# A change to a kernel

A Trainium2 kernel in raw Bass. Each change is traced through the code before it is run; then its result is given, and at the end why.

## The inputs

From the reference program:

~~~python
kernel_name = 'mk_conv_preact_d2_conv_nchw32_ba6612'
_drawn_inputs = setup_inputs
def setup_inputs(seed: int = 0):
    np.random.seed(seed)
    _w = jnp.asarray
    def _rec_inputs():
        import jax
        import jax.numpy as jnp
        _gk = jax.random.key(seed)
        x = -0.0001546 + 1 * jax.random.normal(jax.random.fold_in(_gk, 1), (8, 32, 512, 512), jnp.float32)
        return x
    x = _rec_inputs()
    def _L0_conv_setup():
        import jax, jax.numpy as jnp
        import numpy as np
        from jax import lax
        S_X = 0.05
        S_W = 0.01
        S_OUT = 0.1
        QMIN, QMAX = (-128.0, 127.0)
        N, C_IN, H, W = (16, 32, 512, 512)
        C_OUT, KH, KW = (32, 3, 3)
        def _quantize(v, scale):
            return jnp.clip(jnp.round(v / scale), QMIN, QMAX)
        key = jax.random.key(seed)
        kx, kw, kb = jax.random.split(key, 3)
        x = jax.random.normal(kx, (N, C_IN, H, W), dtype=jnp.float32)
        weight = jax.random.normal(kw, (C_OUT, C_IN, KH, KW), dtype=jnp.float32) * 0.02
        bias = jax.random.normal(kb, (C_OUT,), dtype=jnp.float32) * 0.1
        return {'x': x, 'weight': weight, 'bias': bias}
    _L0_conv_all = _L0_conv_setup()
    _L0_conv_in = {k: v for k, v in _L0_conv_all.items() if k in ('weight', 'bias', )}
    del _L0_conv_all
    def _L1_conv_setup():
        import jax, jax.numpy as jnp
        import numpy as np
        K = 5
        def _adaptive_pool_matrix(size: int, k: int) -> jnp.ndarray:
            P = np.zeros((k, size), np.float32)
            for i in range(k):
                s = i * size // k
                e = -(-(i + 1) * size // k)
                P[i, s:e] = 1.0 / (e - s)
            return jnp.asarray(P)
        key = jax.random.key(seed)
        k1, k2, k3 = jax.random.split(key, 3)
        B, Cin, Cout, H, W = (8, 32, 32, 256, 256)
        x = jax.random.normal(k1, (B, Cin, H, W), jnp.float32)
        conv_w = jax.random.normal(k2, (Cout, Cin), jnp.float32) * (1.0 / np.sqrt(Cin))
        conv_b = jax.random.normal(k3, (Cout,), jnp.float32) * 0.01
        return {'x': x, 'conv_w': conv_w, 'conv_b': conv_b}
    _L1_conv_all = _L1_conv_setup()
    _L1_conv_in = {k: v for k, v in _L1_conv_all.items() if k in ('conv_w', 'conv_b', )}
    del _L1_conv_all
    return {
        "x": x,
        "L0_conv_weight": _L0_conv_in["weight"],
        "L0_conv_bias": _L0_conv_in["bias"],
        "L1_conv_conv_w": _L1_conv_in["conv_w"],
        "L1_conv_conv_b": _L1_conv_in["conv_b"],
    }
def setup_inputs(seed=0):
    import zlib
    import numpy as np
    out = dict(_drawn_inputs(seed))
    spreads = {}
    factors = {}
    for name, (base, spread) in spreads.items():
        noise = np.random.default_rng([zlib.crc32(name.encode()), seed]).standard_normal(out[name].shape)
        drawn = base * np.exp(spread * noise) if base else spread * noise
        out[name] = jnp.asarray(drawn.astype(out[name].dtype))
    for name, factor in factors.items():
        out[name] = (out[name] * factor).astype(out[name].dtype)
    return out
~~~

## The kernel

This version passes the check below. Parts that the changes do not touch are left out, as marked.

~~~python
from contextlib import ExitStack
import concourse.bass as bass
from concourse import mybir
ALU = mybir.AluOpType
ACT = mybir.ActivationFunctionType
AX = mybir.AxisListType
F32 = mybir.dt.float32
F16 = mybir.dt.float16
BF16 = mybir.dt.bfloat16
I8 = mybir.dt.int8
P = 128
C = 32
H = W = 512
Q = P // C
GROUP = 2
NBINS = 5
S_X, S_W, S_OUT = 0.05, 0.01, 0.1
EPS = 1e-5
JB = 8
B_CHUNKS = H // 4 // JB
X_SLOTS = 8
# ... lines 22 to 25 left out
ROWS_IN, ROWS_OUT = 61, 57
BLOCKS = -(-H // ROWS_OUT)
PR = 64
MAIN, EDGE = 2 * ROWS_IN, 2 * ROWS_IN + 1
HW2 = W // 2
FP = HW2 + 2
STEPS = 8
XR_SLOTS = 4
FS = 64.0
NSHIFT = 6
TROW = 2 * NSHIFT * PR
SPLIT = 48
PAIRS_PART = 8
Z_SLOTS = 3
def edges(i):
    return i * H // NBINS, -(-(i + 1) * H // NBINS)
SHARED = [edges(i + 1)[0] for i in range(NBINS - 1)]
# ... lines 43 to 45 left out
J_SEGS = []
# ... lines 47 to 50 left out
NSEG = len(J_SEGS)
# ... lines 52 to 64 left out
def bins_of(r, seg):
    t = J_SEGS[seg][0]
    assert all(bins_of_row(QH * r + t) == bins_of_row(QH * r + u) for u in range(*J_SEGS[seg]))
    return bins_of_row(QH * r + t)
# ... lines 69 to 74 left out
def weights_and_masks(nc, ctx, k, w0, b0, w1, b1):
    def tmp(name, shape, dt):
        return ctx.enter_context(nc.sbuf_tensor(name, shape, dt))
# ... lines 78 to 86 left out
    chain = ctx.enter_context(nc.semaphore("weights_chain"))
    with nc.Block() as block:
        @block.sync
        def _(sp):
            for r in range(Q):
                rows = slice(C * r, C * r + C)
                sp.dma_start(k.w1t[rows, :], w1.rearrange("o c -> c o"), allow_slow_non_contiguous=True).then_inc(loaded, 16)
                sp.dma_start(k.b0col[r::Q, :], b0.rearrange("(o a) -> o a", a=1)).then_inc(loaded, 16)
                sp.dma_start(k.b1col[rows, :], b1.rearrange("(o a) -> o a", a=1)).then_inc(loaded, 16)
            sp.wait_ge(zeroed, 1)
            for r in range(Q):
                sp.dma_start(w0f[r::Q, r, :, :], w0.rearrange("o c h w -> c o (h w)")).then_inc(spread, 16)
# ... lines 99 to 123 left out
        def _(act):
            act.wait_ge(loaded, 16 * (3 * Q))
            act.activation(k.q_bias[:, :], k.b0col[:, :], ACT.Identity, scale=1.0 / S_OUT).then_inc(quantised, 1)
            act.wait_ge(spread, 16 * Q)
            act.activation(w0q[:, :, :, :], w0f[:, :, :, :], ACT.Identity, scale=1.0 / S_W).then_inc(quantised, 1)
# ... lines 129 to 131 left out
            def link(ins):
                steps[0] += 1
                ins.then_inc(chain, 1)
                dve.wait_ge(chain, steps[0])
# ... lines 136 to 156 left out
START = 1
class Counted:
    def __init__(self, nc, ctx):
        self.nc, self.ctx, self.made = nc, ctx, []
    def __call__(self, name):
        s = self.ctx.enter_context(self.nc.semaphore(name))
        self.made.append(s)
        return s
    def start(self, eng):
        for s in self.made:
            eng.sem_inc(s, START)
class GroupStatistics:
    LINKS = 9
    def __init__(self, nc, ctx, k, sem, name, width, ps, turned=False):
        def tmp(n):
            return ctx.enter_context(nc.sbuf_tensor(f"{name}_{n}", [P, width], F32))
        self.k, self.ps, self.width, self.turned = k, ps, width, turned
        self.own_mean, self.mean, self.spread, self.root, self.half, self.rstd = (
            tmp(n) for n in ("own_mean", "mean", "spread", "root", "half", "rstd"))
        self.chain, self.given, self.product_done, self.var_ready, self.root_done = (
            sem(f"{name}_{n}") for n in ("chain", "given", "product_done", "var_ready", "root_done"))
    def link(self, dve, t, n, ins):
        ins.then_inc(self.chain, 1)
        dve.wait_ge(self.chain, t * self.LINKS + n + START)
    def vector_means(self, dve, t, own):
        dve.tensor_copy(self.own_mean[:, :], own[:, :, 0]).then_inc(self.given, 1)
    def vector_spread(self, dve, t, own):
        dve.wait_ge(self.product_done, t * 2 + 1 + START)
        self.link(dve, t, 1, dve.tensor_copy(self.mean[:, :], self.ps[:, 0, 0:self.width]))
        self.link(dve, t, 2, dve.tensor_tensor(self.spread[:, :], self.own_mean[:, :], self.mean[:, :], ALU.subtract))
        self.link(dve, t, 3, dve.tensor_tensor(self.spread[:, :], self.spread[:, :], self.spread[:, :], ALU.mult))
        dve.tensor_tensor(self.spread[:, :], self.spread[:, :], own[:, :, 1], ALU.add).then_inc(self.given, 1)
    def vector_variance(self, dve, t):
        dve.wait_ge(self.product_done, t * 2 + 2 + START)
        dve.tensor_scalar(self.spread[:, :], self.ps[:, 1, 0:self.width], EPS, None, ALU.add).then_inc(self.var_ready, 1)
    def vector_rstd(self, dve, t):
        dve.wait_ge(self.root_done, t + 1 + START)
        self.link(dve, t, 4, dve.reciprocal(self.half[:, :], self.root[:, :]))
        self.link(dve, t, 5, dve.tensor_tensor(self.half[:, :], self.half[:, :], self.spread[:, :], ALU.mult))
        self.link(dve, t, 6, dve.tensor_tensor(self.half[:, :], self.half[:, :], self.root[:, :], ALU.add))
        self.link(dve, t, 7, dve.tensor_scalar(self.half[:, :], self.half[:, :], 0.5, None, ALU.mult))
        self.link(dve, t, 8, dve.reciprocal(self.rstd[:, :], self.half[:, :]))
    def tensor(self, pe, t):
        for i, rhs in enumerate((self.own_mean, self.spread)):
            pe.wait_ge(self.given, t * 2 + i + 1 + START)
            if i and self.turned:
                pe.matmul(self.ps[:, 2, 0:self.width], self.k.turned_group[:, :], self.own_mean[:, :], start=True, stop=True)
            group = self.k.turned_group if i and self.turned else self.k.same_group
            pe.matmul(self.ps[:, i, 0:self.width], group[:, :], rhs[:, :], start=True, stop=True).then_inc(self.product_done, 1)
    def scalar(self, act, t):
        act.wait_ge(self.var_ready, t + 1 + START)
        act.activation(self.root[:, :], self.spread[:, :], ACT.Sqrt).then_inc(self.root_done, 1)
def quantised_conv(nc, nb, k, x, x1, own, sums):
    with ExitStack() as ctx:
        def sb(name, shape, dt):
            return ctx.enter_context(nc.sbuf_tensor(name, shape, dt))
        sem = Counted(nc, ctx)
        N = B_CHUNKS
        xt = sb("b_x", [P, X_SLOTS, JB, W], F32)
# ... lines 216 to 232 left out
        ps = ctx.enter_context(nc.psum_tensor("b_ps", [P, 3, 2, 512], F32))
        ps_g = ctx.enter_context(nc.psum_tensor("b_ps_g", [P, 2, 512], F32))
# ... lines 235 to 250 left out
        chain = sem("b_chain")
        all_taken = sem("b_all_taken")
        aggregated = sem("b_aggregated")
        gs = GroupStatistics(nc, ctx, k, sem, "b_gs", 1, ps_g)
# ... lines 255 to 261 left out
        x1v = x1.rearrange("b c (r n j) w -> b n (c r) j w", j=JB, r=Q)
# ... lines 263 to 285 left out
        block = ctx.enter_context(nc.Block())
# ... lines 287 to 369 left out
        def _(pe):
            def body(b, more):
                for n in range(N):
                    for i in range(G):
# ... lines 374 to 383 left out
                        for j in range(2):
# ... lines 385 to 389 left out
                            for y in (1, 0, 2):
                                for d in range(3):
                                    last = pe.matmul(ps[:, g % 3, j, :], k.w0main[:, y, d, :, :].rearrange("p o r -> p (o r)"),
# ... lines 393 to 401 left out
        def _(dve):
# ... lines 403 to 409 left out
            def take(tile, n, j0, rows):
                for j in range(rows):
                    last = dve.bn_stats(st_x[:, n * JB + j0 + j, :], tile[:, j, :])
# ... lines 413 to 424 left out
            def body(b, more):
                tail = [0]
                def link(ins):
                    tail[0] += 1
                    ins.then_inc(chain, 1)
                    dve.wait_ge(chain, b * TAIL + tail[0] + START)
                for n in range(N):
                    s = n % X_SLOTS
                    for m in TAKEN[n] if more else ():
                        if m < RESIDENT:
                            dve.wait_ge(x_loaded[m], loads_at(b + 1, m) + START)
                            last = take(xt[:, m, :, :], m, 0, JB)
# ... lines 437 to 445 left out
                    for h in range(2):
                        g = 2 * n + h
                        dve.wait_ge(out_rounded, b * (G * N) + 2 * g + 2 + START)
                        rows = xt[:, s, 4 * h:4 * h + 4, :]
# ... lines 450 to 461 left out
                    for i in range(0, NBINS - 1, 2):
                        lo, step = SHARED[i], SHARED[i + 1] - SHARED[i]
                        last = dve.tensor_copy(cols[:, i:i + 2, n * JB:(n + 1) * JB],
# ... lines 465 to 481 left out
            for i, n in enumerate([*range(AHEAD, N), *range(AHEAD)]):
                dve.wait_ge(x_loaded[n % X_SLOTS], LOAD * (i // X_SLOTS + 1) + START)
                last = take(xt[:, n % X_SLOTS, :, :], n, 0, JB).then_inc(first_read, 1)
# ... lines 485 to 492 left out
        @block.gpsimd
        def _(pool):
            def body(b):
                for n in range(N):
                    s = n % X_SLOTS
                    pool.wait_ge(measured, b * N + n + 1 + START)
                    pool.dma_start(x1v[b, n, :, :, :], xt[:, s, :, :]).then_inc(x1_stored[s], 16)
            for s in range(X_SLOTS):
                pool.dma_start(starter[0:1, s:s + 1], x[0, 0, 0:1, 0:1]).then_inc(x1_stored[s], 16)
            with pool.Fori(0, nb) as b:
# ... lines 503 to 679 stand in the diff
            return ctx.enter_context(nc.sbuf_tensor(name, shape, dt))
        self.xt = sb("c_x", [P, 2, ROWS_IN, P], F32)
        self.z = sb("c_z", [P, Z_SLOTS, 2, PAIRS_PART, P], F16)
        self.feat = sb("c_feat", [P, 2, 2, C, FP], F16)
        self.starter = sb("c_starter", [P, XR_SLOTS], F32)
        self.x1_loaded = [ctx.enter_context(nc.semaphore(f"c_x1_loaded{i}")) for i in range(2)]
        self.stored = [ctx.enter_context(nc.semaphore(f"c_stored{i}")) for i in range(XR_SLOTS)]
def rows_in(i):
    return (2 if i == 0 else 0), min(ROWS_IN, H + 2 - ROWS_OUT * i)
def load_block(eng, buffers, slot, x1, i):
    lo, hi = rows_in(i)
# ... lines 691 to 708 stand in the diff
        zh_done, zl_done = sem("c_zh_done"), sem("c_zl_done")
        conv_done, fh_done, fl_done = sem("c_conv_done"), sem("c_fh_done"), sem("c_fl_done")
        band_done, even_out, odd_out = sem("c_band_done"), sem("c_even_out"), sem("c_odd_out")
        begun = sem("c_begun")
        N = BLOCKS
        TILES = N * STEPS
        assert TILES % XR_SLOTS == 0
        last_rows = H - ROWS_OUT * (N - 1)
        def rows_out(i):
            return min(ROWS_OUT, H - ROWS_OUT * i)
        def xr_rows(m, lo, hi):
            base = PR * (m % XR_SLOTS % 2)
            return xr[base + lo:base + hi, m % XR_SLOTS // 2, :, :]
        x1v = out.rearrange("b c h (q w) -> b q c h w", q=Q)
# ... lines 723 to 726 left out
        def own(j):
# ... lines 728 to 758 left out
        block = ctx.enter_context(nc.Block())
        @block.sync
        def _(sp):
            def load_last_edge(p, e):
                sp.dma_start(tt[EDGE:EDGE + 1, :, :, :, :].rearrange("k o t w m -> k o (t w m)"),
                             bias_d[2:3, e::2, :, :][:, p, :, :]).then_inc(edge_loaded, 16)
            def group(p, e, j, pointwise, banded):
                if not banded:
                    for g in range(4):
                        load_table(sp, p, e, g)
                for s in range(STEPS):
                    if s == 6 and pointwise and (j + 2 < N or another(p, e)):
                        load_x1(sp, p, e, j + 2)
                    if banded and j == 3 and s == 2:
# ... lines 773 to 781 stand in the diff
                    return
                if pointwise:
                    pool.wait_ge(x1_loaded[x_slot(e, j)], loads_of(p, e, j))
                for s in range(STEPS):
                    m = STEPS * (j - 1) + s
                    n, r0 = rows_out(j - 1), ROWS_OUT * (j - 1)
                    pool.wait_ge(odd_out, count(p, e, TILES, m + 1) + START)
                    pool.wait_ge(even_out, count(p, e, TILES, m + 1) + START)
                    for lo, hi in ((0, SPLIT), (SPLIT, n)):
                        pool.dma_start(out[e::2][p, 4 * s:4 * s + 4, r0 + lo:r0 + hi, :].rearrange("c h w -> h c w"),
                                       xr_rows(m, lo, hi), accum_op=ALU.add).then_inc(stored[m % XR_SLOTS], 16)
# ... lines 793 to 799 left out
        def scale_of(e, j):
            col = (e + j // N) % 2
# ... lines 802 to 809 left out
        def wait_slot(eng, p, e, m):
            eng.wait_ge(stored[m % XR_SLOTS], count(p, e, TILES // XR_SLOTS * 32, m // XR_SLOTS * 32) + 16)
        @block.scalar
        def _(act):
            def high(p, e, j, part):
                act.wait_ge(x1_loaded[x_slot(e, j)], loads_of(p, e, j))
                if j in (0, N - 1, N) and part == 0:
                    act.wait_ge(zero_rows, count(p, e, 2, 2 if j == N - 1 else 3 if j == N else 1) + START)
                if (e, j) != (0, 0) or part >= Z_SLOTS:
                    act.wait_ge(conv_done, count(p, e, TILES, STEPS * j + part - Z_SLOTS + 1) + START)
                act.activation(split_part(0, j, part), positions(e, j, part), ACT.Identity, scale=scale_of(e, j)).then_inc(zh_done, 1)
            def group(p, e, j, pointwise, banded):
# ... lines 822 to 827 stand in the diff
                    if pointwise:
                        act.wait_ge(conv_done, count(p, e, TILES, STEPS * j + s + 1) + START)
                        dst = feat[0:MAIN, (e * N + j) % 2, 0, :, 1:FP - 1].rearrange("p o (q j) -> p o q j", q=Q)[:, :, :, 8 * s:8 * s + 8]
                        act.activation(dst, cps[0:MAIN, s % 2, :, :].rearrange("p j (q o) -> p o q j", q=Q), ACT.Identity).then_inc(fh_done, 1)
                        nxt = ahead(p, e, j, s + 3)
                        if nxt is not None:
# ... lines 834 to 839 stand in the diff
                        act.activation(res, conv, ACT.Identity, scale=1.0 / FS).then_inc(odd_out, 1)
# ... lines 841 to 846 stand in the diff
            def low(p, e, j, part):
                dve.wait_ge(zh_done, count(p, e, STEPS * N, STEPS * j + part + 1) + START)
                dve.scalar_tensor_tensor(split_part(1, j, part), positions(e, j, part), scale_of(e, j), split_part(0, j, part),
# ... lines 850 to 857 stand in the diff
                    if pointwise and s == 3 and j == N - 2:
                        dve.wait_ge(zl_done, count(p, e, STEPS * N, STEPS * (N - 2)) + START)
                        dve.memset(xt[:, x_slot(e, N - 1), rows_in(N - 1)[1]:, :], 0.0).then_inc(zero_rows, 1)
                    if pointwise and s == 3 and j == N - 1 and another(p, e):
                        dve.wait_ge(zl_done, count(p, e, STEPS * N, STEPS * (N - 1)) + START)
                        dve.memset(xt[:, x_slot(e, N), 0:2, :], 0.0)
                        dve.tensor_copy(scale_of(e, N), rstd[:, e + 1::2][:, bass.ds(p, 1)]).then_inc(zero_rows, 1)
                    if pointwise:
                        nxt = ahead(p, e, j, s + 2)
                        if nxt is not None:
                            low(p, e, *nxt)
                        dve.wait_ge(fh_done, count(p, e, TILES, STEPS * j + s + 1) + START)
                        hi, lo = (feat[0:MAIN, (e * N + j) % 2, t, :, 1:FP - 1].rearrange("p o (q j) -> p o q j", q=Q)[:, :, :, 8 * s:8 * s + 8]
# ... lines 871 to 883 stand in the diff
            wh = k.wh[:, :, :].rearrange("p q o -> p (q o)")
            wl = k.wl[:, :, :].rearrange("p q o -> p (q o)")
            def pointwise(p, e, j, s):
                pe.wait_ge(zl_done, count(p, e, STEPS * N, STEPS * j + s + 1) + START)
                pe.wait_ge(fl_done, count(p, e, TILES, max(0, STEPS * j + s - 1)) + START)
                for c in range(8):
                    zh, zl = (z[:, (STEPS * j + s) % Z_SLOTS, t, c, :] for t in range(2))
# ... lines 891 to 893 left out
                    last = pe.matmul(dst, zl, wh, start=False, stop=True)
                last.then_inc(conv_done, 1)
            def banded(p, e, i, s):
                rows = EDGE + 1 if i in (0, N - 1) else MAIN + 1
# ... lines 898 to 904 left out
                pe.wait_ge(odd_out, count(p, e, TILES, max(0, STEPS * i + s - 1)) + START)
                for o in range(4 * s, 4 * s + 4):
                    n = 0
                    for d in range(3):
                        for tp, fp in ((0, 0), (0, 1), (1, 0)):
                            last = pe.matmul(tps[:, s % 2, o % 4, :], tt[0:rows, o, tp, 2 * d:2 * d + 2, :].rearrange("k w m -> k (w m)"), feat[0:rows, (e * N + i) % 2, fp, o, d:d + HW2],
                                             start=(n == 0), stop=(n == 8))
                            n += 1
                last.then_inc(band_done, 1)
            def group(p, e, j, do_pointwise, do_banded):
                for s in range(STEPS):
                    if do_pointwise:
# ... lines 917 to 922 stand in the diff
    table_d = nc.dram_tensor("table_scratch", [nb + 1, 2, C * TROW], F16).ap()
    bias_d = nc.dram_tensor("bias_scratch", [3, nb, C, 2 * 3 * 2 * PR], F16).ap()
    with ExitStack() as ctx:
        def sb(name, shape, dt):
            return ctx.enter_context(nc.sbuf_tensor(name, shape, dt))
        k = Consts()
        k.wh = sb("w1_high", [P, Q, C], F16)
        k.wl = sb("w1_low", [P, Q, C], F16)
        k.same_group = sb("same_group", [P, P], F32)
        k.same_channel = sb("same_channel", [P, P], F32)
        k.w1t = sb("w1t", [P, C], F32)
        k.b1col = sb("b1col", [P, 1], F32)
        k.quarter = sb("quarter", [P, Q], F32)
        k.inside = sb("inside", [P, 2], F32)
        k.turned_group = sb("turned_group", [P, P], F32)
        k.bin_weight = sb("bin_weight", [P, NBINS, NBINS], F32)
        own = sb("own", [P, nb, 2], F32)
        mean = sb("mean", [P, nb], F32)
        rstd = sb("rstd", [P, nb], F32)
        sums = sb("sums", [P, nb, NSEG, 2 * NBINS - 1], F32)
        with ExitStack() as first:
            def early(name, shape, dt):
                return first.enter_context(nc.sbuf_tensor(name, shape, dt))
            k.w0main = early("w0main", [P, 3, 3, C, Q], BF16)
            k.b0col = early("b0col", [P, 1], F32)
            k.q_bias = early("q_bias", [P, 1], F32)
            with ExitStack() as tmp:
                k.wf = tmp.enter_context(nc.sbuf_tensor("w1_diag", [P, Q, C], F32))
# ... lines 951 to 959 stand in the diff
    import numpy as _np
    import concourse.bacc as _bacc
    from concourse import mybir as _mybir
    from concourse.bass_utils import run_bass_kernel_spmd as _run
    nc = _bacc.Bacc("TRN2", target_bir_lowering=False, num_devices=1)
    arrays, args = {}, []
    for name in _INS:
        a = _np.ascontiguousarray(inputs[name])
        arrays[f"in_{name}_dram"] = a
        args.append(nc.dram_tensor(f"in_{name}_dram", a.shape, _mybir.dt.from_np(a.dtype), kind="ExternalInput").ap())
    for i, (shape, dtype) in enumerate(_OUTS):
        dt = _mybir.dt.from_np(_np.dtype(dtype))
        args.append(nc.dram_tensor(f"out_{i}_dram", shape, dt, kind="ExternalOutput").ap())
# ... lines 973 to 976 left out
~~~

## The check

Each version is built for the chip and then run in the instruction-level simulator with its race detector on. The run must end, and the outputs must be finite and agree with the reference within bounds. A version can fail by a data race, a semaphore race, a deadlock, NaN or inf, wrong values, a read of memory that it has not written, or a refusal by the build. The simulator fills memory that was never written with NaN and refuses most reads of bytes that still belong to an earlier tile. The race detector takes semaphore waits and drains, with what follows from them, as order. Queue order serves between TensorE's matmuls and transposes, except in the row-tile case below; on another engine it does not order a compute instruction's write after an earlier compute instruction's read, whatever the distance. It also counts as data races, when nothing orders them, two engines on one PSUM bank and 32-partition quadrant, reads included; two matmuls from different row tiles of one tiling mode into one bank and quadrant; and two Pool instructions in which different Q7 cores both read or both write the same 16 partitions, the cores being counted from each operand's start partition. A wait on an engine's compute instruction covers its earlier compute instructions. Most reads of SBUF or PSUM bytes last written under another tensor's name are refused, padding included.

## Change 1, to the kernel above

~~~diff
--- before.py
+++ after.py
@@ -503,177 +503,172 @@
                 body(b)
             for s in range(X_SLOTS):
                 pool.wait_ge(x1_stored[s], nb * 2 * STORE + 16)
-def statistics_of_x1(nc, nb, k, own, mean, rstd, buffers, x1):
-    with ExitStack() as ctx:
-        sem = Counted(nc, ctx)
-        ps = ctx.enter_context(nc.psum_tensor("s_ps", [P, 3, 512], F32))
-        gs = GroupStatistics(nc, ctx, k, sem, "s_gs", nb, ps, turned=True)
-        kept = sem("s_kept")
-        filled, edged = sem("s_filled"), sem("s_edged")
-        block = ctx.enter_context(nc.Block())
-        x1v = x1.rearrange("b c h (q w) -> b q c h w", q=Q)
-        feat, z = buffers.feat, buffers.z
-        @block.sync
-        def _(sp):
-            sem.start(sp)
-            for j in range(2):
-                load_block(sp, buffers, j, x1v[0], j)
-        @block.gpsimd
-        def _(pool):
-            for m in range(XR_SLOTS):
-                pool.dma_start(buffers.starter[0:1, m:m + 1], k.b1col[0:1, 0:1]).then_inc(buffers.stored[m], 16)
-            pool.memset(feat[96:P, 0, 0, :, :], 1.0).then_inc(filled, 1)
-            pool.memset(feat[96:P, 1, 0, :, :], 1.0).then_inc(filled, 1)
-            pool.wait_ge(filled, 4 + START)
-            pool.memset(feat[:, :, :, :, 0:1].rearrange("p a b c d -> p (a b c) d"), 0.0)
-            pool.memset(feat[:, :, :, :, FP - 1:FP].rearrange("p a b c d -> p (a b c) d"), 0.0).then_inc(edged, 1)
-            pool.wait_ge(edged, 1 + START)
-        @block.tensor
-        def _(pe):
-            gs.tensor(pe, 0)
-        @block.scalar
-        def _(act):
-            gs.scalar(act, 0)
-        @block.vector
-        def _(dve):
-            gs.vector_means(dve, 0, own)
-            for slot in range(2):
-                dve.memset(feat[96:P, slot, 1, :, :], 0.0).then_inc(filled, 1)
-            gs.vector_spread(dve, 0, own)
-            gs.vector_variance(dve, 0)
-            gs.vector_rstd(dve, 0)
-            dve.tensor_copy(rstd[:, :], gs.rstd[:, :])
-            dve.tensor_copy(mean[:, :], ps[:, 2, 0:nb]).then_inc(kept, 1)
-            for t in range(Z_SLOTS):
-                dve.memset(z[:, t, :, :, MAIN:P].rearrange("p b c d -> p (b c) d"), 0.0)
-            dve.wait_ge(kept, 1 + START)
-def filters(nc, nb, k, sums, mean, rstd, table_d, bias_d):
-    lots = -(-nb // 4)
-    with ExitStack() as ctx:
+def bin_spans():
+    out = []
+    for i in range(NBINS):
+        for r in range(Q):
+            ms = [m for m in range(NSEG) if i in bins_of(r, m)]
+            if ms:
+                assert ms == list(range(ms[0], ms[-1] + 1))
+                out.append((i, r, ms[0], ms[-1] + 1))
+    return out
+class FilterTables:
+    def __init__(self, nc, ctx, k, nb, sums, mean, rstd, table_d, bias_d, ps):
+        self.k, self.nb, self.sums, self.mean, self.rstd = k, nb, sums, mean, rstd
+        self.table_d, self.bias_d, self.ps = table_d, bias_d, ps
+        self.lots = -(-nb // 4)
+        self.spans = bin_spans()
+        self.chain, self.bins_ready, self.products, self.scaled, self.tables_ready = (
+            ctx.enter_context(nc.semaphore(n)) for n in ("f_chain", "f_bins_ready", "f_products", "f_scaled", "f_tables_ready"))
+        self.stored = [ctx.enter_context(nc.semaphore(f"f_stored{lot}")) for lot in range(self.lots)]
+        self.steps = 0
+    def bin_buffers(self, nc, ctx):
+        def sb(name, shape):
+            return ctx.enter_context(nc.sbuf_tensor(name, shape, F32))
+        nb = self.nb
+        self.part = sb("f_part", [P, len(self.spans), nb, 2 * NBINS - 1])
+        self.rows = sb("f_rows", [P, nb, NBINS, 2 * NBINS - 1])
+        self.bins = sb("f_bins", [P, nb, NBINS, NBINS])
+        self.pooled = sb("f_pooled", [P, nb, NBINS * NBINS])
+        self.mr = sb("f_mr", [P, nb])
+    def table_buffers(self, nc, ctx):
         def sb(name, shape, dt=F32):
             return ctx.enter_context(nc.sbuf_tensor(name, shape, dt))
-        def sem(name):
-            return ctx.enter_context(nc.semaphore(name))
-        rows = sb("f_rows", [P, nb, NBINS, 2 * NBINS - 1])
-        bins = sb("f_bins", [P, nb, NBINS, NBINS])
-        pooled = sb("f_pooled", [P, nb, NBINS * NBINS])
-        mr = sb("f_mr", [P, nb])
-        fl = sb("f_filter", [P, lots, 25])
-        split = sb("f_split", [P, lots, 2, 25], F16)
-        table = sb("f_table", [P, lots, 2, 2, NSHIFT, PR], F16)
-        blank = sb("f_blank", [1, PR], F16)
-        bias = sb("f_bias", [P, lots])
-        taps = sb("f_taps", [P, lots, 5, NBINS + 2])
-        coef = sb("f_coef", [P, lots, 5, 3, 2])
-        csplit = sb("f_csplit", [P, lots, 2, 5, 3, 2], F16)
-        bias_rows = sb("f_bias_rows", [P, lots, 3, 2, 3, 2, PR], F16)
-        ps = ctx.enter_context(nc.psum_tensor("f_ps", [P, 3, 512], F32))
-        chain, bins_ready, products, scaled, tables_ready, stored = (
-            sem(n) for n in ("f_chain", "f_bins_ready", "f_products", "f_scaled", "f_tables_ready", "f_stored"))
-        block = ctx.enter_context(nc.Block())
-        @block.tensor
-        def _(pe):
-            pe.wait_ge(bins_ready, 1)
-            pe.matmul(ps[:, 0, 0:nb * 25], k.same_channel[:, :], bins[:, :, :, :].rearrange("p b i l -> p (b i l)"),
-                      start=True, stop=True).then_inc(products, 1)
-            pe.wait_ge(scaled, 1)
-            for b in range(nb):
-                col, lot = C * (b % 4), b // 4
-                pe.matmul(ps[col:col + C, 1, 32 * lot:32 * lot + 25], k.w1t[0:C, :], pooled[0:C, b, :], start=True, stop=True)
-            for b in range(nb):
-                col, lot = C * (b % 4), b // 4
-                last = pe.matmul(ps[col:col + C, 2, lot:lot + 1], k.w1t[0:C, :], mr[0:C, b:b + 1], start=True, stop=True)
-            last.then_inc(products, 1)
-        @block.vector
-        def _(dve):
-            steps = [0]
-            def link(ins):
-                steps[0] += 1
-                ins.then_inc(chain, 1)
-                dve.wait_ge(chain, steps[0])
-            dve.memset(blank[:, :], 0.0)
-            link(dve.memset(table[:, :, :, :, :, :].rearrange("p a b c d e -> p (a b c d e)"), 0.0))
-            given = set()
+        lots = self.lots
+        self.table, self.bias_rows = [], []
+        for lot in range(lots):
+            if lot == 1:
+                sb("f_apart", [P, 128])
+            self.table.append(sb(f"f_table{lot}", [P, 2, 2, NSHIFT, PR], F16))
+            self.bias_rows.append(sb(f"f_bias_rows{lot}", [P, 3, 2, 3, 2, PR], F16))
+        self.fl = sb("f_filter", [P, lots, 25])
+        self.split = sb("f_split", [P, lots, 2, 25], F16)
+        self.bias = sb("f_bias", [P, lots])
+        self.taps = sb("f_taps", [P, lots, 5, NBINS + 2])
+        self.coef = sb("f_coef", [P, lots, 5, 3, 2])
+        self.csplit = sb("f_csplit", [P, lots, 2, 5, 3, 2], F16)
+        self.blank = sb("f_blank", [1, PR], F16)
+    def link(self, dve, ins):
+        self.steps += 1
+        ins.then_inc(self.chain, 1)
+        dve.wait_ge(self.chain, self.steps)
+    def tensor(self, pe):
+        k, nb, ps = self.k, self.nb, self.ps
+        pe.wait_ge(self.bins_ready, 1)
+        pe.matmul(ps[:, 0, 64:64 + nb * 25], k.same_channel[:, :], self.bins[:, :, :, :].rearrange("p b i l -> p (b i l)"),
+                  start=True, stop=True).then_inc(self.products, 1)
+        pe.wait_ge(self.scaled, 1)
+        for b in range(nb):
+            col, lot = C * (b % 4), b // 4
+            pe.matmul(ps[col:col + C, 1, 64 + 32 * lot:64 + 32 * lot + 25], k.w1t[0:C, :], self.pooled[0:C, b, :], start=True, stop=True)
+        for b in range(nb):
+            col, lot = C * (b % 4), b // 4
+            last = pe.matmul(ps[col:col + C, 2, 64 + lot:64 + lot + 1], k.w1t[0:C, :], self.mr[0:C, b:b + 1], start=True, stop=True)
+        last.then_inc(self.products, 1)
+    def vector_pooled(self, dve):
+        k, nb, sums, rows, bins, part = self.k, self.nb, self.sums, self.rows, self.bins, self.part
+        for n, (i, r, m0, m1) in enumerate(self.spans):
+            last = dve.tensor_reduce(part[:, n, :, :], sums[:, :, m0:m1, :].rearrange("p b m l -> p b l m"), axis=AX.X, op=ALU.add)
+        self.link(dve, last)
+        turns = [[n for n, t in enumerate(self.spans) if t[0] == i] for i in range(NBINS)]
+        for i in range(NBINS):
+            n = turns[i][0]
+            r = self.spans[n][1]
+            last = dve.tensor_scalar(rows[:, :, i, :], part[:, n, :, :], k.quarter[:, r:r + 1], None, ALU.mult)
+        self.link(dve, last)
+        for turn in range(1, max(len(t) for t in turns)):
             for i in range(NBINS):
-                for r in range(Q):
-                    for m in range(NSEG):
-                        if i not in bins_of(r, m):
-                            continue
-                        quarter = k.quarter[:, r:r + 1]
-                        if i not in given:
-                            link(dve.tensor_scalar(rows[:, :, i, :], sums[:, :, m, :], quarter, None, ALU.mult))
-                        else:
-                            link(dve.scalar_tensor_tensor(rows[:, :, i, :], sums[:, :, m, :], quarter,
-                                                          rows[:, :, i, :], ALU.mult, ALU.add))
-                        given.add(i)
-            link(dve.tensor_copy(bins[:, :, :, :], rows[:, :, :, 0:NBINS]))
-            link(dve.tensor_tensor(bins[:, :, :, 0:NBINS - 1], bins[:, :, :, 0:NBINS - 1], rows[:, :, :, NBINS:], ALU.add))
-            dve.tensor_tensor(bins[:, :, :, 1:NBINS], bins[:, :, :, 1:NBINS], rows[:, :, :, NBINS:], ALU.add).then_inc(bins_ready, 1)
-            dve.wait_ge(products, 1)
-            for b in range(nb):
-                link(dve.tensor_tensor(pooled[:, b, :], ps[:, 0, 25 * b:25 * b + 25],
-                                       k.bin_weight[:, :, :].rearrange("p i l -> p (i l)"), ALU.mult))
-                link(dve.tensor_scalar(pooled[:, b, :], pooled[:, b, :], mean[:, b:b + 1], rstd[:, b:b + 1],
-                                       ALU.subtract, ALU.mult))
-            dve.tensor_tensor(mr[:, :], mean[:, :], rstd[:, :], ALU.mult).then_inc(scaled, 1)
-            dve.wait_ge(products, 2)
-            for lot in range(lots):
-                n = min(4, nb - 4 * lot) * C
-                link(dve.tensor_scalar(fl[0:n, lot, :], ps[0:n, 1, 32 * lot:32 * lot + 25], FS, k.b1col[0:n, :], ALU.mult, ALU.add))
-                link(dve.tensor_copy(split[0:n, lot, 0, :], fl[0:n, lot, :]))
-                link(dve.tensor_tensor(split[0:n, lot, 1, :], fl[0:n, lot, :], split[0:n, lot, 0, :], ALU.subtract))
-                v = split[0:n, lot, :, :].rearrange("p t (k l) -> p t k l", k=NBINS)
-                for u in range(NBINS):
-                    for p_in in range(2):
-                        last = dve.tensor_copy(table[0:n, lot, p_in, :, 1 - p_in:1 - p_in + NBINS, ROWS_IN - NBINS + u],
-                                               v[:, :, NBINS - 1 - u, :])
-                link(last)
-            link(dve.memset(taps[:, :, :, :], 0.0))
-            link(dve.memset(bias_rows[:, :, :, :, :, :, :].rearrange("p a b c d e f -> p (a b c d e f)"), 0.0))
-            for lot in range(lots):
-                n = min(4, nb - 4 * lot) * C
-                link(dve.tensor_scalar(bias[0:n, lot:lot + 1], ps[0:n, 2, lot:lot + 1], -FS, k.b1col[0:n, :], ALU.mult, ALU.add))
-                link(dve.tensor_scalar(bias[0:n, lot:lot + 1], bias[0:n, lot:lot + 1], 1.0 / FS, None, ALU.mult))
-                f = fl[0:n, lot, :].rearrange("p (k l) -> p k l", k=NBINS)
-                def col(kind):
-                    return taps[0:n, lot, kind, 1:NBINS + 1]
-                link(dve.tensor_tensor(col(0), f[:, 0, :], f[:, 1, :], ALU.add))
-                link(dve.tensor_copy(col(1), col(0)))
-                for r in range(2, NBINS):
-                    link(dve.tensor_tensor(col(0), col(0), f[:, r, :], ALU.add))
-                link(dve.tensor_copy(col(2), f[:, 0, :]))
-                link(dve.tensor_copy(col(3), f[:, NBINS - 1, :]))
-                link(dve.tensor_tensor(col(4), f[:, NBINS - 2, :], f[:, NBINS - 1, :], ALU.add))
-                for p_out in range(2):
-                    lo = 1 - p_out
-                    link(dve.tensor_tensor(coef[0:n, lot, :, :, 1 - p_out], taps[0:n, lot, :, lo:lo + 5:2],
-                                           taps[0:n, lot, :, lo + 1:lo + 6:2], ALU.add))
-                link(dve.tensor_scalar(coef[0:n, lot, :, :, :], coef[0:n, lot, :, :, :], bias[0:n, lot:lot + 1], None, ALU.mult))
-                link(dve.tensor_scalar(coef[0:n, lot, 1:, :, :], coef[0:n, lot, 1:, :, :], -1.0, None, ALU.mult))
-                link(dve.tensor_copy(csplit[0:n, lot, 0, :, :, :], coef[0:n, lot, :, :, :]))
-                link(dve.tensor_tensor(csplit[0:n, lot, 1, :, :, :], coef[0:n, lot, :, :, :], csplit[0:n, lot, 0, :, :, :], ALU.subtract))
-                last_row = H - 1 - ROWS_OUT * (BLOCKS - 1)
-                for part in range(2):
-                    for kind, row, h in ((0, 0, 0), (1, 1, 0), (2, 1, 1), (3, 2, last_row - 1), (4, 2, last_row)):
-                        link(dve.tensor_copy(bias_rows[0:n, lot, row, part, :, :, h], csplit[0:n, lot, part, kind, :, :]))
-                    m = 1
-                    while m < PR:
-                        link(dve.tensor_copy(bias_rows[0:n, lot, 0, part, :, :, m:2 * m], bias_rows[0:n, lot, 0, part, :, :, 0:m]))
-                        m *= 2
-            dve.nop().then_inc(tables_ready, 1)
-        @block.sync
-        def _(sp):
-            sp.wait_ge(tables_ready, 1)
-            for lot in range(lots):
-                n = min(4, nb - 4 * lot)
-                for a in range(2):
-                    sp.dma_start(table_d[4 * lot:4 * lot + n, a, :].rearrange("b (o m) -> b o m", o=C),
-                                 table[0:n * C, lot, a, :, :, :].rearrange("p t w m -> p (t w m)")).then_inc(stored, 16)
-                for row in range(3):
-                    sp.dma_start(bias_d[row, 4 * lot:4 * lot + n, :, :].rearrange("b o m -> (b o) m"),
-                                 bias_rows[0:n * C, lot, row, :, :, :, :].rearrange("p t d e h -> p (t d e h)")).then_inc(stored, 16)
-            sp.dma_start(table_d[nb, 0:1, 0:PR], blank[:, :]).then_inc(stored, 16)
-            sp.wait_ge(stored, 16 * (5 * lots + 1))
+                if turn < len(turns[i]):
+                    n = turns[i][turn]
+                    r = self.spans[n][1]
+                    last = dve.scalar_tensor_tensor(rows[:, :, i, :], part[:, n, :, :], k.quarter[:, r:r + 1], rows[:, :, i, :],
+                                                    ALU.mult, ALU.add)
+            self.link(dve, last)
+        self.link(dve, dve.tensor_copy(bins[:, :, :, :], rows[:, :, :, 0:NBINS]))
+        self.link(dve, dve.tensor_tensor(bins[:, :, :, 0:NBINS - 1], bins[:, :, :, 0:NBINS - 1], rows[:, :, :, NBINS:], ALU.add))
+        dve.tensor_tensor(bins[:, :, :, 1:NBINS], bins[:, :, :, 1:NBINS], rows[:, :, :, NBINS:], ALU.add).then_inc(self.bins_ready, 1)
+        self.link(dve, dve.tensor_tensor(self.mr[:, :], self.mean[:, :], self.rstd[:, :], ALU.mult))
+        for lot in range(self.lots):
+            dve.memset(self.table[lot][:, :, :, :, :].rearrange("p b c d e -> p (b c d e)"), 0.0)
+        dve.memset(self.blank[:, :], 0.0)
+        dve.wait_ge(self.products, 1)
+        for b in range(nb):
+            last = dve.tensor_tensor(self.pooled[:, b, :], self.ps[:, 0, 64 + 25 * b:64 + 25 * b + 25],
+                                     k.bin_weight[:, :, :].rearrange("p i l -> p (i l)"), ALU.mult)
+        self.link(dve, last)
+        for b in range(nb):
+            last = dve.tensor_scalar(self.pooled[:, b, :], self.pooled[:, b, :], self.mean[:, b:b + 1], self.rstd[:, b:b + 1],
+                                     ALU.subtract, ALU.mult)
+        last.then_inc(self.scaled, 1)
+        self.link(dve, dve.memset(self.taps[:, :, :, :], 0.0))
+        for lot in range(self.lots):
+            last = dve.memset(self.bias_rows[lot][:, :, :, :, :, :].rearrange("p b c d e f -> p (b c d e f)"), 0.0)
+        self.link(dve, last)
+        dve.wait_ge(self.products, 2)
+        for lot in range(self.lots):
+            n = min(4, nb - 4 * lot) * C
+            dve.tensor_scalar(self.fl[0:n, lot, :], self.ps[0:n, 1, 64 + 32 * lot:64 + 32 * lot + 25], FS, k.b1col[0:n, :], ALU.mult, ALU.add)
+            last = dve.tensor_scalar(self.bias[0:n, lot:lot + 1], self.ps[0:n, 2, 64 + lot:64 + lot + 1], -FS, k.b1col[0:n, :], ALU.mult, ALU.add)
+        self.link(dve, last)
+    def vector_tables(self, dve, lot):
+        k, ps, fl, split, taps, coef, csplit = self.k, self.ps, self.fl, self.split, self.taps, self.coef, self.csplit
+        table, bias, bias_rows = self.table[lot], self.bias, self.bias_rows[lot]
+        link = self.link
+        n = min(4, self.nb - 4 * lot) * C
+        link(dve, dve.tensor_copy(split[0:n, lot, 0, :], fl[0:n, lot, :]))
+        dve.tensor_scalar(bias[0:n, lot:lot + 1], bias[0:n, lot:lot + 1], 1.0 / FS, None, ALU.mult)
+        link(dve, dve.tensor_tensor(split[0:n, lot, 1, :], fl[0:n, lot, :], split[0:n, lot, 0, :], ALU.subtract))
+        v = split[0:n, lot, :, :].rearrange("p t (k l) -> p t k l", k=NBINS)
+        for u in range(NBINS):
+            for p_in in range(2):
+                last = dve.tensor_copy(table[0:n, p_in, :, 1 - p_in:1 - p_in + NBINS, ROWS_IN - NBINS + u],
+                                       v[:, :, NBINS - 1 - u, :])
+        last.then_inc(self.tables_ready, 1)
+        f = fl[0:n, lot, :].rearrange("p (k l) -> p k l", k=NBINS)
+        def col(kind):
+            return taps[0:n, lot, kind, 1:NBINS + 1]
+        dve.tensor_copy(col(2), f[:, 0, :])
+        dve.tensor_copy(col(3), f[:, NBINS - 1, :])
+        dve.tensor_tensor(col(4), f[:, NBINS - 2, :], f[:, NBINS - 1, :], ALU.add)
+        link(dve, dve.tensor_tensor(col(1), f[:, 0, :], f[:, 1, :], ALU.add))
+        link(dve, dve.tensor_tensor(col(0), col(1), f[:, 2, :], ALU.add))
+        for r in range(3, NBINS):
+            link(dve, dve.tensor_tensor(col(0), col(0), f[:, r, :], ALU.add))
+        for p_out in range(2):
+            lo = 1 - p_out
+            last = dve.tensor_tensor(coef[0:n, lot, :, :, 1 - p_out], taps[0:n, lot, :, lo:lo + 5:2],
+                                     taps[0:n, lot, :, lo + 1:lo + 6:2], ALU.add)
+        link(dve, last)
+        link(dve, dve.tensor_scalar(coef[0:n, lot, :, :, :], coef[0:n, lot, :, :, :], bias[0:n, lot:lot + 1], None, ALU.mult))
+        link(dve, dve.tensor_scalar(coef[0:n, lot, 1:, :, :], coef[0:n, lot, 1:, :, :], -1.0, None, ALU.mult))
+        link(dve, dve.tensor_copy(csplit[0:n, lot, 0, :, :, :], coef[0:n, lot, :, :, :]))
+        link(dve, dve.tensor_tensor(csplit[0:n, lot, 1, :, :, :], coef[0:n, lot, :, :, :], csplit[0:n, lot, 0, :, :, :], ALU.subtract))
+        last_row = H - 1 - ROWS_OUT * (BLOCKS - 1)
+        for kind, row, h in ((0, 0, 0), (1, 1, 0), (2, 1, 1), (3, 2, last_row - 1), (4, 2, last_row)):
+            last = dve.tensor_copy(bias_rows[0:n, row, :, :, :, h], csplit[0:n, lot, :, kind, :, :])
+        link(dve, last)
+        m = 1
+        while m < PR:
+            last = dve.tensor_copy(bias_rows[0:n, 0, :, :, :, m:2 * m].rearrange("p t d e h -> p (t d e) h"),
+                                   bias_rows[0:n, 0, :, :, :, 0:m].rearrange("p t d e h -> p (t d e) h"))
+            m *= 2
+            if m < PR:
+                link(dve, last)
+        last.then_inc(self.tables_ready, 1)
+    def store(self, eng, lot):
+        n = min(4, self.nb - 4 * lot)
+        eng.wait_ge(self.tables_ready, 2 * lot + 1)
+        for a in range(2):
+            eng.dma_start(self.table_d[4 * lot:4 * lot + n, a, :].rearrange("b (o m) -> b o m", o=C),
+                          self.table[lot][0:n * C, a, :, :, :].rearrange("p t w m -> p (t w m)")).then_inc(self.stored[lot], 16)
+        if lot == 0:
+            eng.dma_start(self.table_d[self.nb, 0:1, 0:PR], self.blank[:, :]).then_inc(self.stored[lot], 16)
+        eng.wait_ge(self.tables_ready, 2 * lot + 2)
+        for row in range(3):
+            eng.dma_start(self.bias_d[row, 4 * lot:4 * lot + n, :, :].rearrange("b o m -> (b o) m"),
+                          self.bias_rows[lot][0:n * C, row, :, :, :, :].rearrange("p t d e h -> p (t d e h)")).then_inc(self.stored[lot], 16)
+    def wait_stored(self, eng, lot):
+        eng.wait_ge(self.stored[lot], 16 * (6 if lot == 0 else 5))
 class BlockBuffers:
     def __init__(self, nc, ctx):
         def sb(name, shape, dt):
@@ -691,18 +686,26 @@
     r0 = ROWS_OUT * i - 2
     for q in range(Q):
         eng.dma_start(buffers.xt[C * q:C * q + C, slot, lo:hi, :], x1[q, :, r0 + lo:r0 + hi, :]).then_inc(buffers.x1_loaded[slot], 16)
-def depthwise(nc, nb, k, rstd, buffers, table_d, bias_d, out):
+def depthwise(nc, nb, k, sums, own_stats, mean, rstd, buffers, table_d, bias_d, out):
     with ExitStack() as ctx:
         def sb(name, shape, dt):
             return ctx.enter_context(nc.sbuf_tensor(name, shape, dt))
         sem = Counted(nc, ctx)
         xt, z, feat = buffers.xt, buffers.z, buffers.feat
         x1_loaded, stored = buffers.x1_loaded, buffers.stored
-        tt = sb("c_tt", [P, C, 2, NSHIFT, PR], F16)
-        xr = sb("c_xr", [P, XR_SLOTS // 2, 4, W], F32)
-        rs = sb("c_rs", [P, 2], F32)
         cps = ctx.enter_context(nc.psum_tensor("c_cps", [P, 2, 8, P], F32))
         tps = ctx.enter_context(nc.psum_tensor("c_tps", [P, 2, 4, HW2], F32))
+        ps = tps[:, :, :, :].rearrange("p a c w -> p (a c w)").rearrange("p (b w) -> p b w", w=512)
+        rs = sb("c_rs", [P, 2], F32)
+        gs = GroupStatistics(nc, ctx, k, sem, "s_gs", nb, ps, turned=True)
+        ft = FilterTables(nc, ctx, k, nb, sums, mean, rstd, table_d, bias_d, ps)
+        kept, filled, cleared = sem("s_kept"), sem("s_filled"), sem("s_cleared")
+        with ExitStack() as before_tables:
+            ft.bin_buffers(nc, before_tables)
+        tt = sb("c_tt", [P, C, 2, NSHIFT, PR], F16)
+        with ExitStack() as before_outputs:
+            ft.table_buffers(nc, before_outputs)
+        xr = sb("c_xr", [P, XR_SLOTS // 2, 4, W], F32)
         edge_loaded = sem("c_edge_loaded")
         t_loaded = [sem(f"c_t_loaded{i}") for i in range(4)]
         zero_rows = sem("c_zero_rows")
@@ -773,9 +776,23 @@
                         sp.wait_ge(band_done, count(p, e, TILES, STEPS) + START)
                         load_last_edge(p, e)
             sem.start(sp)
+            for j in range(2):
+                load_block(sp, buffers, j, x1v[0], j)
+            ft.wait_stored(sp, 0)
             run(sp, group)
         @block.gpsimd
         def _(pool):
+            for m in range(XR_SLOTS):
+                pool.dma_start(buffers.starter[0:1, m:m + 1], k.b1col[0:1, 0:1]).then_inc(stored[m], 16)
+            pool.memset(feat[96:P, 0, 0, :, 1:FP - 1], 1.0)
+            pool.memset(feat[96:P, 0, 1, :, 1:FP - 1], 0.0)
+            pool.memset(feat[96:P, 1, 0, :, 1:FP - 1], 1.0).then_inc(filled, 1)
+            pool.wait_ge(filled, 1 + START)
+            pool.memset(feat[:, :, :, :, 0:1].rearrange("p a b c d -> p (a b c) d"), 0.0)
+            pool.memset(feat[:, :, :, :, FP - 1:FP].rearrange("p a b c d -> p (a b c) d"), 0.0).then_inc(cleared, 1)
+            ft.store(pool, 0)
+            if ft.lots > 1:
+                ft.store(pool, 1)
             pool.wait_ge(begun, START)
             def group(p, e, j, pointwise, banded):
                 if not banded:
@@ -822,6 +839,7 @@
                 if not banded:
                     for part in range(Z_SLOTS):
                         high(p, e, 0, part)
+                    act.wait_ge(cleared, 1 + START)
                 elif pointwise:
                     act.wait_ge(band_done, count(p, e, TILES, STEPS * (j - 1)) + START)
                 for s in range(STEPS):
@@ -834,6 +852,10 @@
                             high(p, e, *nxt)
                     if banded:
                         m = STEPS * (j - 1) + s
+                        if (e, m) == (0, 0):
+                            ft.wait_stored(act, 0)
+                        if (e, m) == (0, 2) and ft.lots > 1:
+                            ft.wait_stored(act, 1)
                         wait_slot(act, p, e, m)
                         act.wait_ge(band_done, count(p, e, TILES, m + 1) + START)
                         res, conv = half_out(m, rows_out(j - 1), 1)
@@ -841,6 +863,7 @@
                         if pointwise and j == N and s % 2:
                             load_table(act, p, e + 1, s // 2)
             act.wait_ge(begun, START)
+            gs.scalar(act, 0)
             run(act, group)
         @block.vector
         def _(dve):
@@ -850,8 +873,7 @@
                                          ALU.mult, ALU.subtract).then_inc(zl_done, 1)
             def group(p, e, j, pointwise, banded):
                 if not banded:
-                    dve.tensor_copy(rs[:, 0:1], rstd[:, 0:1])
-                    dve.memset(xt[:, 0, 0:2, :], 0.0).then_inc(zero_rows, 1)
+                    dve.wait_ge(cleared, 1 + START)
                     low(p, e, 0, 0)
                     low(p, e, 0, 1)
                 for s in range(STEPS):
@@ -871,13 +893,34 @@
                                   for t in range(2))
                         dve.tensor_tensor(lo, cps[0:MAIN, s % 2, :, :].rearrange("p j (q o) -> p o q j", q=Q), hi,
                                           ALU.subtract).then_inc(fl_done, 1)
+                    if not banded and s == 2:
+                        dve.memset(feat[96:P, 1, 1, :, 1:FP - 1], 0.0)
+                    if not banded and s == STEPS - 1 and ft.lots > 1:
+                        ft.vector_tables(dve, 1)
                     if banded:
                         m = STEPS * (j - 1) + s
+                        if (e, m) == (0, 0):
+                            ft.wait_stored(dve, 0)
+                        if (e, m) == (0, 2) and ft.lots > 1:
+                            ft.wait_stored(dve, 1)
                         wait_slot(dve, p, e, m)
                         dve.wait_ge(band_done, count(p, e, TILES, m + 1) + START)
                         res, conv = half_out(m, rows_out(j - 1), 0)
                         dve.tensor_scalar(res, conv, 1.0 / FS, None, ALU.mult).then_inc(even_out, 1)
             dve.wait_ge(begun, START)
+            gs.vector_means(dve, 0, own_stats)
+            dve.memset(xt[:, 0, 0:2, :], 0.0)
+            gs.vector_spread(dve, 0, own_stats)
+            gs.vector_variance(dve, 0)
+            for t in range(Z_SLOTS):
+                dve.memset(z[:, t, :, :, MAIN:P].rearrange("p b c d -> p (b c) d"), 0.0)
+            gs.vector_rstd(dve, 0)
+            dve.tensor_copy(rs[:, 0:1], gs.rstd[:, 0:1]).then_inc(zero_rows, 1)
+            dve.tensor_copy(rstd[:, :], gs.rstd[:, :])
+            dve.tensor_copy(mean[:, :], ps[:, 2, 0:nb]).then_inc(kept, 1)
+            dve.wait_ge(kept, 1 + START)
+            ft.vector_pooled(dve)
+            ft.vector_tables(dve, 0)
             run(dve, group)
         @block.tensor
         def _(pe):
@@ -917,6 +960,8 @@
                         pointwise(p, e, j, s)
                     if do_banded:
                         banded(p, e, j - 1, s)
+            gs.tensor(pe, 0)
+            ft.tensor(pe)
             run(pe, group)
 def conv_preact_2(nc, x, w0, b0, w1, b1, out):
     nb = x.shape[0]
@@ -951,9 +996,7 @@
                 weights_and_masks(nc, tmp, k, w0, b0, w1, b1)
             quantised_conv(nc, nb, k, x, out, own, sums)
         buffers = BlockBuffers(nc, ctx)
-        statistics_of_x1(nc, nb, k, own, mean, rstd, buffers, out)
-        filters(nc, nb, k, sums, mean, rstd, table_d, bias_d)
-        depthwise(nc, nb, k, rstd, buffers, table_d, bias_d, out)
+        depthwise(nc, nb, k, sums, own, mean, rstd, buffers, table_d, bias_d, out)
 _INS = ["x", "L0_conv_weight", "L0_conv_bias", "L1_conv_conv_w", "L1_conv_conv_b"]
 _OUTS = [((8, 32, 512, 512), "float32")]
 def kernel(**inputs):
~~~

### Trace

1. Hunks in order.
   - `statistics_of_x1` and `filters` go, with their block barriers. `bin_spans` and class `FilterTables` (plain semaphores `f_*`, `f_stored{lot}`) come.
   - `depthwise` allocates `cps`, `tps`, then `ps` as a view of `tps`, `rs`, `gs`, and bin buffers (freed before `tt`) and table buffers (freed before `xr`).
   - SP: loads blocks 0 and 1, then `ft.wait_stored(sp, 0)`. Pool: starters, `feat` memsets, table stores.
   - ACT: `cleared` wait, stored waits, `gs.scalar`. DVE: statistics, filters, the second lot at s = 7 of the first group, stored waits. PE: `gs.tensor`, `ft.tensor`.

2. PSUM. `cps` is 2·8·128 fp32 = 4 banks and `tps` is 2·4·256 = 4 banks, 8 in all. `ps` has 4 banks of 512. `gs` uses columns 0:8 of banks 0, 1, 2; `ft` uses 64:264 of bank 0, 64:121 of bank 1 and 64:66 of bank 2.
   Can PE write a bank that DVE is reading? Bank 0 is rewritten after `bins_ready`, which DVE raises after its mean copy. Banks 1 and 2 are rewritten after `scaled`, later than the variance and mean reads. DVE then reads them after `products` 2. The Trainium skill's PSUM page says `first_mm` clears bits, not data, so the lot-1 matmul with `start=True` leaves lot 0's columns in place. All small matmuls use row tile 0.

3. Does the first `banded` write to `tps` overtake DVE's last read of `ps`? PE's `pointwise` comes first and waits `zl_done` ≥ 1+START; DVE raises that only in `run`, after `vector_pooled`. Ordered.

4. Bin buffers over `tt`. With quarters of 128 rows and bins 0–103, 102–205, 204–308, 307–410, 409–512, there are 8 spans: (0,0),(1,0),(1,1),(2,1),(2,2),(3,2),(3,3),(4,3). `part` is 8·8·9·4 = 2304 B, `rows` 1440, `bins` 800, `pooled` 800, `mr` 32: 5376 B inside `tt`'s 49152.
   Who overwrites them? SP's `load_table`, after `wait_stored(sp, 0)`. That rests on pool DMAs after `tables_ready`, after DVE's `products` 2, after PE's reads of `pooled` and `mr`. Closed.

5. Table buffers over `xr`. A table is 2·2·6·64·2 = 3072 B and bias rows are 3·2·3·2·64·2 = 4608, so lot 0 takes 7680. `f_apart` adds 512, so lot 1 starts at 8192, which is where `xr[:, 1]` starts.
   Tiles m = 0, 1 write `xr[:, 0]`; ACT and DVE wait `stored[0]` ≥ 96 at m = 0 (2 tables + 1 blank + 3 rows = 6). Tiles 2, 3 write `xr[:, 1]`, over lot 1, `fl`, `split`, `bias` and part of `taps`; both engines wait `stored[1]` ≥ 80 (5 DMAs) at m = 2.
   Are DVE's own reads of `fl` covered for both writers? `tables_ready` 4 is raised by lot 1's last copy and pool waits for it before the last three DMAs, so yes.

6. Space, each tensor padded to 32 B. Constants: 2528 plus `sums` 288·NSEG. Bin cuts inside a quarter at 25, 26, 51, 52, 76, 77, 102, 103 suggest NSEG = 9 (its definition is left out), so 5120. Buffers: 62464 + 12288 + 66048 + 32 = 140832. `rs` and `gs`: 224. `tt`: 49152. Running total 195328.
   Table phase: 15872 + 224 + 224 + 32 + 288 + 256 + 256 + 128 = 17280, giving 212608 of about 212,800 (about 208 KiB, by the skill's SBUF page). It fits by about 200 B. The `xr` phase is 211712.

7. Statistics on DVE. The `xt` memset precedes `zero_rows`, now raised by the `rs` copy; the count of 1 is kept. ACT's `high` for part 0 waits 1+START, so `rs`, the `xt` rows and the `z` memsets are done. `low` reads `rs` after `zh_done`, which follows from that. `kept` covers the `rstd` and `mean` copies before `vector_pooled`.

8. `vector_pooled`. The reduces are linked before the first `rows` products. `turns` has lengths 1, 2, 2, 2, 1, so there is one more turn, linked. `bins` adds are linked. `mr` is linked, the `pooled` products too, and the last raises `scaled`. Table memsets are followed by linked instructions before any copy into a table.

9. `vector_tables`. `split` 0 is linked before the subtract; `bias` scaling is covered by that second link. `col(1)` = f0+f1, `col(0)` = col(1)+f2+f3+f4, the old sums, each linked. Bias copies are [n,2,3,2] on both sides. Doubling runs m = 1…32 with a link between trips; the last raises `tables_ready`. Two increments per lot match waits 1, 2, 3, 4. `self.steps` is static; the first group is the prologue (its old body copied the fixed `rstd[:, 0:1]`), though `run` is left out.

10. `feat`. Pool writes partitions 96–127 of (0,0), (0,1), (1,0) over 1:FP-1, then waits `filled` before the edge columns, so cores counted from different starts are ordered. Is (1,1) missed? DVE clears it at s = 2. Its overwrite at j = 1 follows `fh_done` 9, hence `conv_done` 9, hence PE's wait for `fl_done` 7, raised at s = 6 after the memset. ACT and DVE wait `cleared` before writing slot 0.

11. Semaphore races. `filled`, `cleared` and `kept` each get one START and one increment, and waits need both. `begun` now follows pool's setup, whose waits carry START. Starters give 16 to each `stored[m]`, which `wait_slot` includes.

12. Deadlock? Pool's lot-1 store waits on DVE at s = 7 of the first group. That group needs SP's two early loads, ACT and PE, none waiting on pool beyond `cleared`, issued before the stores. SP waits lot 0, which DVE finishes before `run`. No cycle.

13. DRAM. If batch 3's shifted table load ran past its row it would touch batch 4, from lot 1. That load is ACT's at the end of batch 2, after its lot-1 wait. SP's edge loads for later batches follow `band_done`, hence ACT's outputs, hence the same wait.

14. Nothing found fails. The riskiest access is the output write to `xr` over table buffers, closed by `ft.wait_stored(act, 0)` and its companions at m = 2. Remaining doubt is the margin of about 200 B and using handles after their allocation scope ends. The forecast is a pass.

Verdict before the run: it passes the check (chance of passing: 80 in 100).

### Result

The version passed the check. It also gave the right result on a Trainium2 chip.

## Why change 1 passed

A near version failed with a data race:

~~~text
PsumBankConflict: PSUM bank conflict (core 0): PE WRITE(c_tps) and the earlier DVE READ(c_tps) both use PSUM bank 5, partitions 0-31, and nothing orders them: the earlier instruction is DVE instruction #3560 and engine PE is only synchronized with DVE instructions through #3559.
[cut]
~~~

From that version to this one:

~~~diff
--- before.py
+++ after.py
@@ -606,4 +606,9 @@
         self.link(dve, last)
         dve.wait_ge(self.products, 2)
+        for lot in range(self.lots):
+            n = min(4, nb - 4 * lot) * C
+            dve.tensor_scalar(self.fl[0:n, lot, :], self.ps[0:n, 1, 64 + 32 * lot:64 + 32 * lot + 25], FS, k.b1col[0:n, :], ALU.mult, ALU.add)
+            last = dve.tensor_scalar(self.bias[0:n, lot:lot + 1], self.ps[0:n, 2, 64 + lot:64 + lot + 1], -FS, k.b1col[0:n, :], ALU.mult, ALU.add)
+        self.link(dve, last)
     def vector_tables(self, dve, lot):
         k, ps, fl, split, taps, coef, csplit = self.k, self.ps, self.fl, self.split, self.taps, self.coef, self.csplit
@@ -611,6 +616,4 @@
         link = self.link
         n = min(4, self.nb - 4 * lot) * C
-        link(dve, dve.tensor_scalar(fl[0:n, lot, :], ps[0:n, 1, 64 + 32 * lot:64 + 32 * lot + 25], FS, k.b1col[0:n, :], ALU.mult, ALU.add))
-        dve.tensor_scalar(bias[0:n, lot:lot + 1], ps[0:n, 2, 64 + lot:64 + lot + 1], -FS, k.b1col[0:n, :], ALU.mult, ALU.add)
         link(dve, dve.tensor_copy(split[0:n, lot, 0, :], fl[0:n, lot, :]))
         dve.tensor_scalar(bias[0:n, lot:lot + 1], bias[0:n, lot:lot + 1], 1.0 / FS, None, ALU.mult)
~~~

The weak place is PSUM shared between the filter tables and the banded output: `ps` is a view of `tps`, so its second bank is bank 5 (`cps` fills 0 to 3), which `banded` writes at s = 0 for o = 2 and 3. Lot 1's tables are built by `ft.vector_tables(dve, 1)` at the first group's last step.

The near version read `ps[0:n, 1, ...]` inside `vector_tables`. For lot 1 that follows the s = 7 subtract raising `fl_done`. PE's printed waits reach back no later: `pointwise` at j = 1, s = 0 waits for 9 on `zl_done` and 7 on `fl_done`, START aside. The message agrees: PE knows DVE through #3559 and the read is #3560, likely lot 1's `fl` product. It names the tensor only as `c_tps`, and part of PE's waits is left out.

The passing version does both lots' reads in `vector_pooled`, ending with `self.link(dve, last)`, before `run`. PE's first `pointwise` waits for a `zl_done` that DVE raises in `run`, so all reads precede any banded write; the tables then use SBUF copies `fl` and `bias`.

The rule is the checker's and a skill page's: engines on one bank and quadrant need an order. The Trainium skill's PSUM page calls two engines there at once a hardware error on trn2; no chip run of the near version is shown.

The trace in hindsight. The forecast was right. Step 3 decided it: `zl_done` is raised only in `run`, after `vector_pooled`, which now holds every `ps` read of the filter tables.

Step 8 is false in "`bins` adds are linked": the first add is, the last instead raises `bins_ready`. Step 11 is false in "pool's setup, whose waits carry START": `store` waits for `2 * lot + 1` and `2 * lot + 2` without START, and these plain semaphores get none.

Step 6's sums recount to 212608 and about 200 B spare; its NSEG rests on left-out lines, as do step 13's table load and step 9's prologue. The pass settles the space margin and the use of freed handles in this build.

To carry over. When scratch PSUM is made a view of a tensor that a later phase writes, and part of the earlier work is deferred into that phase, check that every read of the view is ordered ahead of that write by waits or drains and what follows from them, for instance that it is, or comes before, a compute instruction of the same engine that the writing engine waits for ahead of its write.
